# A change to a kernel

A Trainium2 kernel in raw Bass. Each change is traced through the code before it is run; then its result is given, and at the end why.

## The inputs

From the reference program:

~~~python
kernel_name = 'mk_xattn_seq_d1_seqx_r4_d6b856'
~~~

The reference program's inputs, by name, type and shape:

~~~text
x: float32 [16, 256, 320]
ctx_2048: float32 [16, 256, 512]
fside_Bx4x4_0: float32 [16, 4, 4]
L0_xattn_w_q: float32 [320, 320]
L0_xattn_w_k: float32 [512, 320]
L0_xattn_w_v: float32 [512, 320]
L0_xattn_w_k_ip: float32 [512, 320]
L0_xattn_w_v_ip: float32 [512, 320]
L0_xattn_w_out: float32 [320, 320]
L0_xattn_b_out: float32 [320]
~~~

## The kernel

This version passes the check below. Parts that the changes do not touch are left out, as marked.

~~~python
import numpy as np
import concourse.bass as bass
from concourse import mybir
from contextlib import ExitStack
B, S, D, C = 16, 256, 320, 512
H, DH = 20, 16
NIP = 4
KEYS = 256
TEXT = KEYS - 2 * NIP
NSP = KEYS - TEXT
GRID = 16
NEG = -10000.0
PAIRS = H // 2
GB = 2
GROUPS = B // GB
GT = GB * S
QUADS = H // 4
OC = -(-H // 8)
SCALE = DH ** -0.5
P = 128
XC, CC = 3, C // P
OT = S // P
MT_ROWS = [128, 128, 64]
TAIL = MT_ROWS[2]
VW = 2 * D
HEAD = 64
MASKS = 1 + NIP
KINDS = 4
MAX_AT = (7, 15)
HALF = PAIRS // 2
SLOTS = 3
TILES = 10
LONE = 15
LAST_HOST = B - 5
def xattn(nc, x, xT, ctxT, ctx_sp, bbox, wq, wk, wv, wk_ip, wv_ip, wo, bias, grid, kaux, vones, out):
    f32, f32r = mybir.dt.float32, mybir.dt.float32r
    ALU = mybir.AluOpType
    ACT = mybir.ActivationFunctionType
    AX = mybir.AxisListType
    q_parts = nc.dram_tensor("q_parts", [2, D, B * S], f32, kind="Internal").ap()
    k_parts = nc.dram_tensor("k_parts", [2, D, B * KEYS], f32, kind="Internal").ap()
    v_rows = nc.dram_tensor("v_rows", [B, 2, P, D], f32, kind="Internal").ap()
    v_sp_rows = nc.dram_tensor("v_sp_rows", [B, NSP, D], f32, kind="Internal").ap()
    aux_rows = nc.dram_tensor("aux_rows", [B, 2 * DH, S], f32, kind="Internal").ap()
    max_rows = nc.dram_tensor("max_rows", [2, 32, S], f32, kind="Internal").ap()
    kaux_rows = nc.dram_tensor("kaux_rows", [2 * DH, KEYS], f32, kind="Internal").ap()
    ctx = ExitStack()
    with ctx:
        def sb(name, shape, dt=f32):
            return ctx.enter_context(nc.sbuf_tensor(name, shape, dt))
        def sem(name):
            return ctx.enter_context(nc.semaphore(name))
# ... lines 53 to 59 left out
        x_all = sb("x_all", [P, 6 * S])
        out_sb = sb("out_sb", [P, OT, D])
        wo_sb = sb("wo_sb", [P, OC, D])
        bias_sb = sb("bias_sb", [P, D])
# ... lines 64 to 91 left out
        def c_raw(g, h):
            cols = o_all[:, at:at + 2 * GT] if g < 2 and h == 1 else raw[:, 0:2 * GT]
            return cols.rearrange("p (c n) -> p c n", c=2)
        def x_raw(g):
            cols = o_all[:, 0:XC * GT] if g < 2 else raw[:, :]
            return cols.rearrange("p (c n) -> p c n", c=XC)
# ... lines 98 to 104 left out
        ksp_parts = o_turned[:, 0:2 * XC * P].bitcast(f32r).rearrange("p (s m n) -> p s m n", s=2, m=XC)
        x_res = x_all[:, 0:2 * OT * D].rearrange("p (u t n) -> p u t n", u=2, t=OT)
        parts = x_all[0:B * NIP, :].rearrange("p (k n) -> p k n", k=6)
        grid_sb, inside, box_mask, dummy_mask = parts[:, 0:2, :], parts[:, 2, :], parts[:, 3, :], parts[0:B, 4, :]
        box_sum = text_mask[0:B * NIP, 2:2 + B]
        def bank(name, n):
            return ctx.enter_context(nc.psum_tensor(name, [P, n * 512], f32))
# ... lines 112 to 115 left out
        def double(b):
            return b == 0 or b - 1 > LAST_HOST
        def score_both(b, p):
            if double(b) and p % 2:
                return score_t[:, :] if b == 0 else score_q[:, 1024:2048]
            return score_q[:, 0:1024]
        def score_bank(b, p, e):
            return score_both(b, p)[:, 512 * e:512 * e + 512]
        def key_bank(b, p):
            return score_q[:, 0:1024] if b == B - 1 and p % 2 else score_t[:, :]
        def out_bank(b, t):
            return score_t[:, 0:D] if b == B - 1 and t else pj[:, 0:D]
        def score_pair(b, p):
            return score_both(b, p).rearrange("p (e t n) -> p e t n", e=2, t=2)
        lone_banks = [pj[:, :], pv[:, :], score_t[:, 0:512], score_t[:, 512:1024], score_q[:, 1536:2048]]
        host_banks = [score_q[:, 1024:1536], score_q[:, 1536:2048]]
        def tile_bank(n):
            return lone_banks[n % 5] if n < LONE else host_banks[n % 2]
        ksp_out = [score_q[:, 0:P], score_q[:, 512:512 + P], score_q[:, 0:P]]
        vsp_psum = score_q[:, 1024:1024 + D]
        covered = score_q[0:B, 512 + P:512 + P + S]
        ld = {n: sem("loaded_" + n) for n in ("sp", "wkip", "wvip", "wq", "wk", "wv", "small", "boxes")}
        w_high = sem("w_high")
        w_low = sem("w_low")
        x_loaded, c_loaded = sem("x_loaded"), [sem("c_loaded0"), sem("c_loaded1")]
        x_high, c_high = sem("x_high"), sem("c_high")
        x_split, c_split = sem("x_split"), sem("c_split")
        x_tail = sem("x_tail")
        tile_ready = sem("tile_ready")
        hi_done, lo_done = sem("hi_done"), sem("lo_done")
        tail_step = sem("tail_step")
        v_evac = sem("v_evac")
        qk_stored = [sem(f"qk_stored{r}") for r in range(3)]
        v_stored = [sem("v_stored0"), sem("v_stored1")]
        ksp_ready, ksp_hi, ksp_lo = sem("ksp_ready"), sem("ksp_hi"), sem("ksp_lo")
        ksp_stored = sem("ksp_stored")
        vsp_ready, vsp_done = sem("vsp_ready"), sem("vsp_done")
        sp_stored = sem("sp_stored")
        preset, mask_step, mask_done = sem("preset"), sem("mask_step"), sem("mask_done")
        covered_ready = sem("covered_ready")
        kaux_stored, kaux_loaded = sem("kaux_stored"), sem("kaux_loaded")
        aux_stored = sem("aux_stored")
        stack_loaded = [sem(f"stack_loaded{w}") for w in range(3)]
        v_loaded, v_spread = sem("v_loaded"), sem("v_spread")
        vsp_loaded = [sem("vsp_loaded0"), sem("vsp_loaded1")]
        xr_loaded = [sem("xr_loaded0"), sem("xr_loaded1")]
        sq_ready, max_done = sem("sq_ready"), sem("max_done")
        rows_turned = sem("rows_turned")
        rows_stored = sem("rows_stored")
        rows_loaded = [sem("rows_loaded0"), sem("rows_loaded1")]
        st_ready, exp_done = sem("st_ready"), sem("exp_done")
        pv_ready, o_evac = sem("pv_ready"), sem("o_evac")
        turned, inv_done, scaled = sem("turned"), sem("inv_done"), sem("scaled")
        biased = sem("biased")
        o_added = sem("o_added")
        o_ready = sem("o_ready")
        out_ready, out_done, out_stored = sem("out_ready"), sem("out_done"), sem("out_stored")
        def wide(w, s):
            return w[:, :, 2 * P * s:2 * P * s + 2 * P]
        def narrow(w, s):
            return w[:, :, 4 * P + TAIL * s:4 * P + TAIL * s + TAIL]
        def need(eng, s, value):
            if not isinstance(value, int) or value > 0:
                eng.wait_ge(s, value)
        def values_of(par, kind, h):
            return v_cur[:, par, kind, 2 * DH * h:2 * DH * (h + 1)]
        def slots(par, kind):
            r = v_cur[:, par, kind, :].rearrange("p (h s n) -> p h s n", h=H, s=2)
            return r[:, :, 0, :], r[:, :, 1, :]
        def q_cols(w, p, e, a, n):
            return q_stacks[w][HEAD * e:HEAD * e + HEAD, p * S + a:p * S + a + n]
        def k_cols(w, p, e, a, n):
            return k_stacks[w][HEAD * e:HEAD * e + HEAD, p * KEYS + a:p * KEYS + a + n]
        def rows_of(stack, kind):
            return stack[kind::KINDS, :].rearrange("p (a n) -> p a n", a=PAIRS).bitcast(f32)
        def turned_blocks(n):
            k = n % SLOTS
            return o_turned[:, k * 2 * S:(k + 1) * 2 * S].rearrange("p (j n) -> p j n", n=32)
        slot = lambda u, p: (PAIRS * u + p) % 4
        def there(b):
            return 0 <= b < B
        def hosted(t):
            return -1 <= t <= LAST_HOST
        def tile_due(t, p):
            if p % 2:
                return None
            n = 5 * (t + 4) + p // 2 - 1
            return n if (hosted(t) if p else hosted(t - 1)) else None
        def tile_freed(eng, n):
            g, j = n // TILES, n % TILES
            if 3 <= j < 7:
                eng.wait_ge(v_evac, 4 * g + j - 2)
            else:
                eng.wait_ge(lo_done, 6 * g + (j if j < 3 else j - 4) + 1)
        block = ctx.enter_context(nc.Block())
        @block.sync
        def _(sp):
            def rows(a):
                return a.rearrange("(c p) n -> p c n", p=P)
            def load_wq():
                sp.dma_start(wq_raw[:, 0:2, :], rows(wq[0:256, :])).then_inc(ld["wq"], 16)
                for at in (0, 64):
                    sp.dma_start(wq_raw[at:at + 64, 2, :], wq[256:320, :]).then_inc(ld["wq"], 16)
            def load_c(g, h):
                if g < 2:
                    need(sp, c_split, 2 * g + h - 1)
                elif h == 0:
                    need(sp, x_tail, g if g > 2 else 0)
                    sp.wait_ge(c_split, 2 * g)
                else:
                    sp.wait_ge(c_split, 2 * g + 1)
                sp.dma_start(c_raw(g, h), rows(ctxT[h * 256:h * 256 + 256, g * GT:(g + 1) * GT]))\
                    .then_inc(c_loaded[h], 16)
            def load_x(g):
                need(sp, x_tail, g)
                if g >= 2:
                    sp.wait_ge(c_split, 2 * g + 2)
                cols = slice(g * GT, (g + 1) * GT)
                sp.dma_start(x_raw(g)[:, 0:2, :], rows(xT[0:256, cols])).then_inc(x_loaded, 16)
                for at in (0, 64):
                    sp.dma_start(x_raw(g)[at:at + 64, 2, :], xT[256:320, cols]).then_inc(x_loaded, 16)
            def store_tile(n):
                g, j = n // TILES, n % TILES
                if 3 <= j < 7:
                    t = j - 3
                    sp.wait_ge(v_evac, 4 * g + t + 1)
                    dst = v_rows.rearrange("b k p n -> (b k) p n")[2 * GB * g + t]
                    sp.dma_start(dst, v_out[:, t % 2, :]).then_inc(v_stored[t % 2], 16)
                else:
                    store_qk(g, j if j < 3 else j - 4)
# ... lines 246 to 258 left out
            def store_rows(b, h):
                sp.wait_ge(rows_turned, 2 * b + h + 1)
                sp.dma_start(max_rows[h].rearrange("r (t i n) -> i r t n", t=2, i=4),
                             row_buf[:, h, :].rearrange("p (t n) -> p t n", t=2)).then_inc(rows_stored, 16)
            def load_rows(b, h):
                sp.wait_ge(rows_stored, 16 * (2 * b + h + 1))
                dst = q_stacks[b % 3][2 * DH - 1::2 * DH, h * HALF * S:(h + 1) * HALF * S]
                sp.dma_start(dst.rearrange("p (a n) -> p a n", a=HALF).bitcast(f32),
                             max_rows[h][0:4 * HALF, :].rearrange("(a x) n -> x a n", x=4)).then_inc(rows_loaded[h], 16)
            sp.dma_start(wk_raw, rows(wk)).then_inc(ld["wk"], 16)
            for h in range(2):
# ... lines 270 to 278 left out
            def load_small():
                sp.dma_start(wo_sb[:, :, :], rows(wo)).then_inc(ld["small"], 16)
                sp.dma_start(bias_sb[:, :], bias.broadcast_to([P, D])).then_inc(ld["small"], 16)
            def load_q(b, j):
                src = q_parts[j // 2, :, b * S:(b + 1) * S].rearrange("(a er) n -> er a n", a=PAIRS)
                sp.dma_start(rows_of(q_stacks[b % 3], j), src).then_inc(stack_loaded[b % 3], 16)
            def load_aux(b):
                sp.dma_start(rows_of(q_stacks[b % 3], KINDS - 1),
                             aux_rows[b].unsqueeze(1).broadcast_to([2 * DH, PAIRS, S])).then_inc(stack_loaded[b % 3], 16)
            def load_k(b, j):
                src = k_parts[j % 2, :, b * KEYS:(b + 1) * KEYS].rearrange("(a er) n -> er a n", a=PAIRS)
                sp.dma_start(rows_of(k_stacks[b % 3], j), src).then_inc(stack_loaded[b % 3], 16)
            def load_stack_k(b):
                for r in range(3):
                    sp.wait_ge(qk_stored[r], 32 * (2 * (b // GB) + 1))
                for j in range(3):
                    load_k(b, j)
            def load_stack_q(b):
                for r in range(3):
                    sp.wait_ge(qk_stored[r], 32 * (2 * (b // GB) + 2))
                for j in range(3):
                    load_q(b, j)
                load_aux(b)
            def load_values(b):
                for r in range(2):
                    sp.wait_ge(v_stored[r], 32 * (b // GB + 1))
                need(sp, v_spread, 2 * b)
                sp.dma_start(v_stage[:, :, :], v_rows[b].rearrange("k p n -> p k n")).then_inc(v_loaded, 16)
                sp.dma_start(slots(b % 2, 2)[0][P - NSP:P], v_sp_rows[b].rearrange("p (h n) -> p h n", h=H))\
                    .then_inc(vsp_loaded[b % 2], 16)
            def load_residual(b):
                sp.dma_start(x_res[:, b % 2, :, :], rows(x[b * S:(b + 1) * S, :])).then_inc(xr_loaded[b % 2], 16)
            def store_out(b):
                sp.wait_ge(out_done, OT * (b + 1))
                sp.dma_start(rows(out[b * S:(b + 1) * S, :]), out_sb[:, :, :]).then_inc(out_stored, 16)
            def lone(first, last):
                for n in range(first, last):
                    store_tile(n)
# ... lines 317 to 330 left out
            def batch(t):
                host, next_, ahead = hosted(t), there(t + 1), there(t + 2)
                g = (t + 4) // 2
                if t >= 0:
                    load_rows(t, 1)
                if hosted(t - 1) or t == -1:
                    store_tile(5 * (t + 4) - 1)
                if host and t % 2 == 0:
                    load_x(g)
                if host and t % 2 and g + 1 < GROUPS:
                    load_c(g + 1, 0)
                if ahead:
                    need(sp, st_ready, PAIRS * t)
                    load_stack_k(t + 2)
                if next_:
                    need(sp, pv_ready, QUADS * t)
                    load_values(t + 1)
                if there(t - 2):
                    store_out(t - 2)
                if t >= 0:
                    load_residual(t)
                if host:
                    store_tile(5 * (t + 4))
                if ahead:
                    load_stack_q(t + 2)
                if next_:
                    store_rows(t + 1, 0)
                if host:
                    store_tile(5 * (t + 4) + 1)
                if next_:
                    load_rows(t + 1, 0)
                if host and t % 2 and g + 1 < GROUPS:
                    load_c(g + 1, 1)
                if host:
                    store_tile(5 * (t + 4) + 2)
                    store_tile(5 * (t + 4) + 3)
                if next_:
                    store_rows(t + 1, 1)
            for t in range(-1, B):
                batch(t)
            store_out(B - 2)
            for t in range(OT):
                sp.wait_ge(out_done, OT * (B - 1) + t + 1)
                at = (B - 1) * S + t * P
                sp.dma_start(out[at:at + P, :], out_sb[:, t, :]).then_inc(out_stored, 16)
            sp.wait_ge(out_stored, 16 * (B - 1 + OT))
        @block.gpsimd
        def _(pool):
            pool.dma_start(boxes[:, :], bbox).then_inc(ld["boxes"], 16)
            pool.dma_start(grid_sb, grid).then_inc(ld["boxes"], 16)
            pool.dma_start(kaux_rows, kaux).then_inc(kaux_stored, 16)
            pool.dma_start(text_mask[:, :], vones).then_inc(ld["boxes"], 16)
            pool.memset(v_cur[:, :, 2, :], 0.0).then_inc(preset, 1)
            pool.memset(max_cols[:, :, :, :].bitcast(f32), 0.0).then_inc(preset, 1)
            pool.memset(zeros[:, :], 0.0).then_inc(preset, 1)
            pool.memset(o_norm_t[:, :, :, :], 0.0).then_inc(preset, 1)
            pool.wait_ge(ld["boxes"], 48)
            pool.wait_ge(preset, 4)
            aux_of = aux_rows.rearrange("b (e r) n -> b e r n", e=2)
            for e in range(2):
                pool.dma_start(aux_of[:, e, MASKS:DH, :], zeros[:, :].unsqueeze(1).broadcast_to(
                    [B, DH - MASKS, S])).then_inc(aux_stored, 16)
            pool.wait_ge(mask_done, 1)
            for e in range(2):
                pool.dma_start(aux_of[:, e, 1:MASKS, :], box_mask).then_inc(aux_stored, 16)
                pool.dma_start(aux_of[:, e, 0, :], dummy_mask).then_inc(aux_stored, 16)
            pool.wait_ge(w_low, 3)
            for par in range(2):
                pool.memset(slots(par, 0)[1], 1.0).then_inc(preset, 1)
                pool.wait_ge(preset, 5 + 3 * par)
                for kind in (1, 2):
                    pool.tensor_scalar(slots(par, kind)[1], slots(par, 0)[1], text_mask[:, kind - 1:kind], None,
                                       ALU.mult).then_inc(preset, 1)
            pool.wait_ge(ld["wvip"], 16)
            pool.wait_ge(kaux_stored, 16)
            for w in range(3):
                pool.dma_start(rows_of(k_stacks[w], KINDS - 1),
                               kaux_rows.unsqueeze(1).broadcast_to([2 * DH, PAIRS, KEYS])).then_inc(kaux_loaded, 16)
            for m, r in enumerate(MT_ROWS):
                pool.wait_ge(ksp_lo, m + 1)
                for s in range(2):
                    pool.dma_start(k_parts[s, m * P:m * P + r, :].rearrange("p (b n) -> p b n", b=B)[:, :, TEXT:KEYS],
                                   ksp_parts[0:r, s, m, :].rearrange("p (b n) -> p b n", b=B).bitcast(f32))\
                        .then_inc(ksp_stored, 16)
            pool.wait_ge(vsp_done, 1)
            pool.dma_start(v_sp_rows.rearrange("b p n -> (b p) n"), vsp_out[:, :]).then_inc(sp_stored, 16)
            def spread_values(b):
                pool.wait_ge(v_loaded, 16 * (b + 1))
                need(pool, pv_ready, QUADS * (b - 1))
                for kind in range(2):
                    pool.tensor_copy(slots(b % 2, kind)[0], v_stage[:, kind, :].rearrange("p (h n) -> p h n", h=H))\
                        .then_inc(v_spread, 1)
            def normalise(b):
                u = b % 2
                pool.wait_ge(xr_loaded[u], 8 * (b - u) + 16)
                pool.tensor_tensor(x_res[:, u, :, :], x_res[:, u, :, :],
                                   bias_sb[:, :].unsqueeze(1).broadcast_to([P, OT, D]), ALU.add).then_inc(biased, 1)
                for k in range(QUADS):
                    n = QUADS * b + k
                    out = turned_blocks(n)[:, :, 0:DH]
                    if k == 2 and b + 1 < B:
                        spread_values(b + 1)
                    pool.wait_ge(inv_done, n + 1)
                    pool.tensor_tensor(out, out, inv_cols[:, n % SLOTS, :].unsqueeze(2).broadcast_to(
                        [P, 2 * S // 32, DH]), ALU.mult).then_inc(scaled, 1)
                    pool.wait_ge(scaled, n + 1)
                    need(pool, o_ready, OC * (b - 1) + k // 2 + 1)
                    half = (k % 2) * DH
                    pool.tensor_tensor(o_norm_t[:, k // 2, :, half:half + DH], out[:, 0:S // 32, :],
                                       out[:, S // 32:, :], ALU.add).then_inc(o_added, 1)
            spread_values(0)
            pool.wait_ge(ld["small"], 32)
            for b in range(B):
                normalise(b)
        @block.scalar
        def _(act):
            def high(dst, src, loaded, value):
                act.wait_ge(loaded, value)
                nc.scalar.activation(dst, src, ACT.Copy).then_inc(w_high, 1)
            def split_c(g, h):
                if h == 0:
                    need(act, tile_ready, TILES * (g - 1) + 7)
                act.wait_ge(c_loaded[h], 16 * (g + 1))
                nc.scalar.activation(c_hi[:, 2 * h:2 * h + 2, :], c_raw(g, h), ACT.Copy).then_inc(c_high, 1)
            def split_x(g):
                act.wait_ge(x_loaded, 48 * (g + 1))
                need(act, tile_ready, TILES * g)
                nc.scalar.activation(x_hi[:, :, :], x_raw(g), ACT.Copy).then_inc(x_high, 1)
            def tile(n):
                g, j = n // TILES, n % TILES
                act.wait_ge(tile_ready, n + 1)
                if 3 <= j < 7:
                    t = j - 3
                    need(act, v_stored[t % 2], 16 * (2 * g + t // 2))
                    out, src = v_out[:, t % 2, :], tile_bank(n)[:, 0:D]
                    if t % 2:
                        nc.scalar.activation(out, src, ACT.Copy, scale=text_mask[:, 0:1]).then_inc(v_evac, 1)
                    else:
                        nc.scalar.activation(out, src, ACT.Copy).then_inc(v_evac, 1)
                else:
                    j = j if j < 3 else j - 4
                    r = MT_ROWS[j % 3]
                    need(act, qk_stored[j % 3], 32 * (2 * g + j // 3))
                    nc.scalar.activation(qk_out[0:r, j % 3, 0, :], tile_bank(n)[0:r, :], ACT.Copy).then_inc(hi_done, 1)
            def high_parts(w, raw, loaded, value):
                act.wait_ge(loaded, value)
                nc.scalar.activation(wide(w, 0), raw[:, :, 0:2 * P], ACT.Copy)
                nc.scalar.activation(narrow(w, 0), raw[:, :, 2 * P:D], ACT.Copy).then_inc(w_high, 1)
            high_parts(wk_hl, wk_raw, ld["wk"], 16)
            for h in range(2):
                split_c(0, h)
            tile(0)
            split_x(0)
            high(wv_hl[:, 0], wv_raw, ld["wv"], 16)
            high_parts(wq_hl, wq_raw, ld["wq"], 48)
            tile(1)
            tile(2)
            high(sp_ctx_hl[:, 0], sp_raw, ld["sp"], 16)
            high(wkip_hl[:, 0], wkip_raw, ld["wkip"], 16)
            high(wvip_hl[:, 0], wvip_raw, ld["wvip"], 16)
            for n in range(3, 5):
                tile(n)
            for m, r in enumerate(MT_ROWS):
                act.wait_ge(ksp_ready, m + 1)
                nc.scalar.activation(ksp_parts[0:r, 0, m, :], ksp_out[m][0:r, :], ACT.Copy).then_inc(ksp_hi, 1)
            act.wait_ge(vsp_ready, 1)
            nc.scalar.activation(vsp_out, vsp_psum, ACT.Copy).then_inc(vsp_done, 1)
            for n in range(5, 7):
                tile(n)
            for h in range(2):
                split_c(1, h)
            for n in range(7, 10):
                tile(n)
            tile(10)
            split_x(1)
            for n in range(11, 14):
                tile(n)
            def evacuate(b, k):
                n = QUADS * b + k
                act.wait_ge(pv_ready, n + 1)
                need(act, turned, n + 1 - SLOTS)
                nc.scalar.activation(o_raw[:, n % SLOTS, :], pv[:, :], ACT.Copy).then_inc(o_evac, 1)
            def batch(t):
                g = (t + 4) // 2
                for p in range(PAIRS):
                    if there(t):
                        act.wait_ge(st_ready, PAIRS * t + p + 1)
                        if p % 2 == 0:
                            need(act, pv_ready, QUADS * t + (p - 4) // 2 + 1)
                        nc.scalar.activation(probs[:, slot(t % 2, p), :], key_bank(t, p), ACT.Exp, scale=SCALE)\
                            .then_inc(exp_done, 1)
                    n = tile_due(t, p) if t >= 0 or p else LONE - 1
                    if n is not None:
                        tile(n)
                    for k, off in EVACUATE.get(p, ()):
                        if there(t + off):
                            evacuate(t + off, k)
                    if hosted(t) and t % 2 and g + 1 < GROUPS and p in SPLIT_C_HI:
                        split_c(g + 1, SPLIT_C_HI[p])
                    if hosted(t) and t % 2 == 0 and p == SPLIT_X_HI:
                        split_x(g)
            batch(-1)
            act.wait_ge(sp_stored, 16)
            for t in range(B + 1):
                batch(t)
        @block.vector
        def _(dve):
            steps = [0]
            def then(ins):
                steps[0] += 1
                ins.then_inc(mask_step, 1)
                dve.wait_ge(mask_step, steps[0])
            def box_masks():
                dve.wait_ge(ld["boxes"], 48)
                gx, gy = grid_sb[:, 0, :], grid_sb[:, 1, :]
                side = lambda c: boxes[:, c:c + 1]
                then(nc.vector.tensor_scalar(inside, gx, side(0), None, ALU.is_ge))
                for g, c, op in ((gx, 2, ALU.is_le), (gy, 1, ALU.is_ge), (gy, 3, ALU.is_le)):
                    then(nc.vector.scalar_tensor_tensor(out=inside, in0=g, scalar=side(c), in1=inside,
                                                        op0=op, op1=ALU.mult))
                then(nc.vector.tensor_scalar(box_mask, inside, -NEG / SCALE, NEG / SCALE, ALU.mult, ALU.add))
            def dummy_masks():
                dve.wait_ge(covered_ready, 1)
                nc.vector.tensor_scalar(dummy_mask, covered, 1.0, NEG / SCALE, ALU.min, ALU.mult)\
                    .then_inc(mask_done, 1)
            n_low = [0]
            def low(dst, raw, hi):
                n_low[0] += 1
                dve.wait_ge(w_high, n_low[0])
                nc.vector.tensor_tensor(dst, raw, hi.bitcast(f32), ALU.subtract).then_inc(w_low, 1)
            def split_c(g, h):
                cc = slice(2 * h, 2 * h + 2)
                dve.wait_ge(c_high, 2 * g + h + 1)
                nc.vector.tensor_tensor(c_lo[:, cc, :], c_raw(g, h), c_hi[:, cc, :].bitcast(f32),
                                        ALU.subtract).then_inc(c_split, 1)
            def split_x(g):
                dve.wait_ge(x_high, g + 1)
                nc.vector.tensor_tensor(x_lo[:, :, :], x_raw(g)[:, 0:2, :], x_hi[:, 0:2, :].bitcast(f32),
                                        ALU.subtract).then_inc(x_split, 1)
                nc.vector.tensor_tensor(x_hi[64:128, 2, :], x_raw(g)[64:128, 2, :],
                                        x_hi[64:128, 2, :].bitcast(f32), ALU.subtract).then_inc(x_tail, 1)
            def tile(n):
                g, j = n // TILES, n % TILES
                if 3 <= j < 7:
                    return
                j = j if j < 3 else j - 4
                r = MT_ROWS[j % 3]
                dve.wait_ge(hi_done, 6 * g + j + 1)
                high_part, low_part = qk_out[0:r, j % 3, 0, :].bitcast(f32), qk_out[0:r, j % 3, 1, :]
                if j % 3 == 2:
                    nc.vector.tensor_tensor(tail_rest[:, :], tile_bank(n)[TAIL:P, :], high_part, ALU.subtract)\
                        .then_inc(tail_step, 1)
                    dve.wait_ge(tail_step, 2 * g + j // 3 + 1)
                    nc.vector.tensor_tensor(low_part, tile_bank(n)[0:r, :], tail_rest[:, :], ALU.add)\
                        .then_inc(lo_done, 1)
                else:
                    nc.vector.tensor_tensor(low_part, tile_bank(n)[0:r, :], high_part, ALU.subtract)\
                        .then_inc(lo_done, 1)
            def maxima(b, p):
                h, at = p // HALF, 4 * (p % HALF)
                if at == 0:
                    need(dve, rows_turned, 2 * b + h - 1)
                dve.wait_ge(sq_ready, PAIRS * b + p + 1)
                both = score_pair(b, p)
                nc.vector.tensor_reduce(out=max_cols[:, h, :, at:at + 4:2].rearrange("p t e -> p e t"),
                                        in_=both[:, :, :, 0:TEXT], op=ALU.max, axis=AX.X, negate=True)
                nc.vector.tensor_reduce(out=max_cols[:, h, :, at + 1:at + 4:2].rearrange("p t e -> p e t"),
                                        in_=both[:, :, :, TEXT:KEYS], op=ALU.max, axis=AX.X, negate=True)\
                    .then_inc(max_done, 1)
            def turn(b, h):
                dve.wait_ge(max_done, PAIRS * b + HALF * (h + 1))
                need(dve, rows_stored, 16 * (2 * b + h - 1))
                nc.vector.transpose(row_buf[:, h, :].rearrange("p (t n) -> p t n", t=2),
                                    max_cols[:, h, :, :].bitcast(f32)).then_inc(rows_turned, 1)
            def low_parts(w, raw):
                n_low[0] += 1
                dve.wait_ge(w_high, n_low[0])
                nc.vector.tensor_tensor(wide(w, 1), raw[:, :, 0:2 * P], wide(w, 0).bitcast(f32), ALU.subtract)
                nc.vector.tensor_tensor(narrow(w, 1), raw[:, :, 2 * P:D], narrow(w, 0).bitcast(f32), ALU.subtract)\
                    .then_inc(w_low, 1)
# ... lines 611 to 619 left out
            tile(1)
            tile(2)
            low(sp_ctx_hl[:, 1], sp_raw, sp_ctx_hl[:, 0])
            low(wkip_hl[:, 1], wkip_raw, wkip_hl[:, 0])
            low(wvip_hl[:, 1], wvip_raw, wvip_hl[:, 0])
            for m, r in enumerate(MT_ROWS):
                dve.wait_ge(ksp_hi, m + 1)
                nc.vector.tensor_tensor(ksp_parts[0:r, 1, m, :], ksp_out[m][0:r, :],
                                        ksp_parts[0:r, 0, m, :].bitcast(f32), ALU.subtract).then_inc(ksp_lo, 1)
            for h in range(2):
                split_c(1, h)
            for n in range(7, 10):
                tile(n)
            tile(10)
            split_x(1)
            tile(11)
            tile(12)
            dve.wait_ge(preset, 4)
            def invert(b, k):
                n = QUADS * b + k
                dve.wait_ge(o_evac, n + 1)
                need(dve, o_added, n + 1 - SLOTS)
                nc.vector.transpose(turned_blocks(n), o_raw[:, n % SLOTS, :].rearrange("p (j n) -> p j n", n=32))\
                    .then_inc(turned, 1)
                dve.wait_ge(turned, n + 1)
                nc.vector.reciprocal(inv_cols[:, n % SLOTS, :], turned_blocks(n)[:, :, DH]).then_inc(inv_done, 1)
            def turn_back(b, c):
                dve.wait_ge(o_added, QUADS * b + min(2 * c + 2, QUADS))
                if c == 0:
                    need(dve, out_ready, OT * (b - 1))
                nc.vector.transpose(o_norm[:, b % 2, c, :].rearrange("p (j n) -> p j n", n=32),
                                    o_norm_t[:, c, :, :]).then_inc(o_ready, 1)
            def finish(b, t):
                dve.wait_ge(out_ready, OT * b + t + 1)
                if t == 0:
                    need(dve, out_stored, 16 * b)
                    dve.wait_ge(biased, b + 1)
                nc.vector.tensor_tensor(out_sb[:, t, :], out_bank(b, t), x_res[:, b % 2, t, :], ALU.add)\
                    .then_inc(out_done, 1)
            def batch(t):
                g = (t + 4) // 2
                for p in range(PAIRS):
                    if there(t + 1):
                        maxima(t + 1, p)
                    n = tile_due(t, p) if t >= 0 or p else None
                    if n is not None:
                        tile(n)
                    for c, off in TURN_BACK.get(p, ()):
                        if there(t + off):
                            turn_back(t + off, c)
                    for k, off in INVERT.get(p, ()):
                        if there(t + off):
                            invert(t + off, k)
                    for m, off in FINISH.get(p, ()):
                        if there(t + off):
                            finish(t + off, m)
                    if hosted(t) and t % 2 and g + 1 < GROUPS and p in SPLIT_C_LO:
                        split_c(g + 1, SPLIT_C_LO[p])
                    if hosted(t) and t % 2 == 0 and p == SPLIT_X_LO:
                        split_x(g)
                    if p % HALF == HALF - 1 and there(t + 1):
                        turn(t + 1, p // HALF)
            for t in range(-1, B + 1):
                batch(t)
            finish(B - 1, OT - 1)
        @block.tensor
        def _(pe):
            mm = nc.tensor.matmul
            def three(out, w_hi, w_lo, x_hi_, x_lo_, start, stop):
                mm(out, w_hi, x_hi_, start=start, stop=False)
                mm(out, w_lo, x_hi_, start=False, stop=False)
                return mm(out, w_hi, x_lo_, start=False, stop=stop)
            def wide_tile(out, w, m, c, x_hi_, x_lo_, start, stop):
                cols = slice(m * P, m * P + P)
                mm(out, wide(w, 0)[:, c, cols], x_hi_, start=start, stop=False)
                last = mm(out, wide(w, 1)[:, c, cols], x_hi_, start=False, stop=stop and x_lo_ is None)
                return last if x_lo_ is None else mm(out, wide(w, 0)[:, c, cols], x_lo_, start=False, stop=stop)
            def narrow_tile(out, w, c, x_hi_, x_lo_, start, stop):
                both = lambda: mm(out, w[:, c, 4 * P:4 * P + 2 * TAIL], x_hi_, start=start, stop=stop)
                high_low = lambda: mm(out[0:TAIL, :], narrow(w, 0)[:, c, :], x_lo_, start=False, stop=False)
                if x_lo_ is None:
                    return both()
                if start:
                    both()
                    return high_low()
                high_low()
                return both()
            def k_tile(g, m, out):
                for c in range(CC):
                    if m == 0 and c % 2 == 0:
                        pe.wait_ge(c_split, 2 * g + c // 2 + 1)
                    x_, ends = (c_hi[:, c, :], c_lo[:, c, :]), (c == 0, c == CC - 1)
                    last = wide_tile(out, wk_hl, m, c, *x_, *ends) if m < 2 else narrow_tile(out, wk_hl, c, *x_, *ends)
                last.then_inc(tile_ready, 1)
            def v_tile(g, t, out):
                keys = slice(t * P, t * P + P)
                for c in range(CC):
                    last = three(out[:, 0:D], c_hi[:, c, keys], c_lo[:, c, keys],
                                 wv_hl[:, 0, c, :], wv_hl[:, 1, c, :], c == 0, c == CC - 1)
                last.then_inc(tile_ready, 1)
            def q_tile(g, m, out):
                for c in range(XC):
                    x_, ends = (x_hi[:, c, :], x_lo[:, c, :] if c < 2 else None), (c == 0, c == XC - 1)
                    last = wide_tile(out, wq_hl, m, c, *x_, *ends) if m < 2 else narrow_tile(out, wq_hl, c, *x_, *ends)
                last.then_inc(tile_ready, 1)
            def query_scores(b, p):
                n = PAIRS * b + p
                if p == 0:
                    pe.wait_ge(stack_loaded[b % 3], 112 * (b // 3 + 1))
                    if b == 0:
                        pe.wait_ge(kaux_loaded, 48)
                if p == 0 or not double(b):
                    need(pe, max_done, n)
                elif n - 1 > 0:
                    pe.wait_ge(max_done, n - 1)
                if p == 1 and b == 0:
                    for n_t in (12, 13):
                        tile_freed(pe, n_t)
                if p == 1 and b == LAST_HOST + 2:
                    for back in (1, 2):
                        tile_freed(pe, TILES * GROUPS - back)
                for tile in range(2):
                    for e in range(2):
                        last = mm(score_bank(b, p, e)[:, tile * KEYS:(tile + 1) * KEYS],
                                  q_cols(b % 3, p, e, tile * P, P), k_cols(b % 3, p, e, 0, KEYS), start=True, stop=True)
                last.then_inc(sq_ready, 1)
            def tile(n):
                g, j = n // TILES, n % TILES
                if g < 1 and j in (0, 3, 7):
                    pe.wait_ge(w_low, {0: 1, 3: 2, 7: 3}[j])
                if j == 7:
                    pe.wait_ge(x_tail, g + 1)
                if n < LONE:
                    if n >= 5:
                        tile_freed(pe, n - 5)
                else:
                    tile_freed(pe, n - (1 if n == LONE else 2))
                out = tile_bank(n)
                if j < 3:
                    k_tile(g, j, out)
                elif j < 7:
                    v_tile(g, j - 3, out)
                else:
                    q_tile(g, j - 7, out)
# ... lines 764 to 782 left out
                tile(n)
            special()
            for n in range(5, LONE):
                tile(n)
            pe.wait_ge(ksp_lo, 3)
            pe.wait_ge(vsp_done, 1)
            pe.wait_ge(mask_done, 1)
            def key_scores(b, p):
                if b == 0 and p == 0:
                    pe.wait_ge(max_done, PAIRS)
                if p % HALF == 0:
                    pe.wait_ge(rows_loaded[p // HALF], 16 * (b + 1))
                if b < B - 1 or p == 0:
                    need(pe, exp_done, PAIRS * b + p)
                elif p == 1:
                    pe.wait_ge(max_done, PAIRS * B)
                else:
                    pe.wait_ge(exp_done, PAIRS * b + p - 1)
                both = key_bank(b, p)
                for tile in range(2):
                    for e in range(2):
                        last = mm(both[:, 512 * e + S * tile:512 * e + S * tile + S],
                                  k_cols(b % 3, p, e, tile * P, P), q_cols(b % 3, p, e, 0, S), start=True, stop=True)
                last.then_inc(st_ready, 1)
            def values(b, k):
                u = b % 2
                if k == 0:
                    pe.wait_ge(v_spread, 2 * (b + 1))
                    pe.wait_ge(vsp_loaded[u], 8 * (b - u) + 16)
                need(pe, o_evac, QUADS * b + k)
                pe.wait_ge(exp_done, PAIRS * b + 2 * (k + 1))
                for kind in range(3):
                    tile = min(kind, 1)
                    for t in range(4):
                        a = (t % 2) * 2 * S + tile * S
                        at = S if kind == 2 else 0
                        last = mm(pv[32 * t:32 * t + 32, at:at + S], values_of(u, kind, 4 * k + t),
                                  probs[:, slot(u, 2 * k + t // 2), a:a + S],
                                  start=kind != 1, stop=kind != 0)
                last.then_inc(pv_ready, 1)
            def project_out(b, t, c):
                if t == 0:
                    pe.wait_ge(o_ready, OC * b + c + 1)
                if c == 0:
                    need(pe, out_done, OT * b + (t if b < B - 1 else 0))
                last = mm(out_bank(b, t), o_norm[:, b % 2, c, t * P:t * P + P], wo_sb[:, c, :],
                          start=c == 0, stop=c == OC - 1)
                if c == OC - 1:
                    last.then_inc(out_ready, 1)
            def batch(t):
                if t == 0:
                    pe.wait_ge(ld["small"], 32)
                    for back in range(1, 6):
                        tile_freed(pe, LONE - back)
                    pe.wait_ge(preset, 10)
                for p in range(PAIRS):
                    if there(t):
                        key_scores(t, p)
                    if there(t + 1):
                        query_scores(t + 1, p)
                    for k, off in VALUES.get(p, ()):
                        if there(t + off):
                            values(t + off, k)
                    for m, k in (OUT if t < B else LAST_OUT).get(p, ()):
                        if there(t - 1):
                            project_out(t - 1, m, k)
                    if hosted(t) and p % 2:
                        tile(5 * (t + 4) + p // 2)
            for t in range(-1, B + 1):
                batch(t)
VALUES = {p: [((p - 2) // 2, 0)] for p in range(2, PAIRS, 2)}
VALUES[0] = [(QUADS - 1, -1)]
EVACUATE = {2: [(0, 0)], 4: [(1, 0)], 6: [(2, 0)], 8: [(3, 0)], 0: [(4, -1)]}
INVERT = {3: [(0, 0)], 5: [(1, 0)], 7: [(2, 0)], 9: [(3, 0)], 1: [(4, -1)]}
TURN_BACK = {8: [(0, 0)], 2: [(1, -1)], 4: [(2, -1)]}
OUT = {3: [(0, 0), (0, 1)], 5: [(0, 2)], 9: [(1, 0), (1, 1), (1, 2)]}
LAST_OUT = {3: [(0, 0), (1, 0), (0, 1), (1, 1)], 5: [(0, 2), (1, 2)]}
FINISH = {7: [(0, -1)], 0: [(1, -2)]}
SPLIT_C_HI, SPLIT_C_LO = {5: 0, 8: 1}, {6: 0, 9: 1}
SPLIT_X_HI, SPLIT_X_LO = 7, 8
_INS = ["x", "xT", "ctxT", "ctx_sp", "bbox", "wq", "wk", "wv", "wk_ip", "wv_ip", "wo", "bias",
        "grid", "kaux", "vones"]
def kernel(x, ctx_2048, fside_Bx4x4_0, L0_xattn_w_q, L0_xattn_w_k, L0_xattn_w_v, L0_xattn_w_k_ip,
           L0_xattn_w_v_ip, L0_xattn_w_out, L0_xattn_b_out):
    import numpy as _np
    import concourse.bacc as _bacc
    from concourse import mybir as _mybir
    from concourse.bass_utils import run_bass_kernel_spmd as _run
    f = _np.float32
    ctx = _np.asarray(ctx_2048)
    wo = _np.zeros((2 * OC, 4, DH, D), f)
    wo[:QUADS] = _np.asarray(L0_xattn_w_out).reshape(QUADS, 4, DH, D)
    wo = wo.reshape(OC, 2, 4, DH, D).transpose(0, 2, 1, 3, 4)
    line = _np.arange(GRID, dtype=f) * f(1.0 / (GRID - 1))
    line[-1] = 1
    gy, gx = _np.meshgrid(line, line, indexing="ij")
    kaux = _np.zeros((2, DH, KEYS), f)
    kaux[:, 0, TEXT:TEXT + NIP] = 1
    for j in range(NIP):
        kaux[:, 1 + j, TEXT + NIP + j] = 1
    kaux[:, MAX_AT[0], :TEXT] = 1
    kaux[:, MAX_AT[1], TEXT:] = 1
    kaux = kaux.reshape(2 * DH, KEYS)
# ... lines 886 to 903 left out
    args = [nc.dram_tensor("in_" + n, arrays[n].shape, _mybir.dt.from_np(arrays[n].dtype),
                           kind="ExternalInput").ap() for n in _INS]
    args.append(nc.dram_tensor("out", (B * S, D), _mybir.dt.float32, kind="ExternalOutput").ap())
# ... lines 907 to 910 left out
~~~

## The check

Each version is built for the chip and then run in the instruction-level simulator with its race detector on. The run must end, and the outputs must be finite and agree with the reference within bounds. A version can fail by a data race, a semaphore race, a deadlock, NaN or inf, wrong values, a read of memory that it has not written, or a refusal by the build. The simulator fills memory that was never written with NaN and refuses most reads of bytes that still belong to an earlier tile.

## Change 1, to the kernel above

~~~diff
--- before.py
+++ after.py
@@ -169,6 +169,7 @@
         biased = sem("biased")
         o_added = sem("o_added")
         o_ready = sem("o_ready")
+        out_evac = sem("out_evac")
         out_ready, out_done, out_stored = sem("out_ready"), sem("out_done"), sem("out_stored")
         def wide(w, s):
             return w[:, :, 2 * P * s:2 * P * s + 2 * P]
@@ -192,6 +193,16 @@
             k = n % SLOTS
             return o_turned[:, k * 2 * S:(k + 1) * 2 * S].rearrange("p (j n) -> p j n", n=32)
         slot = lambda u, p: (PAIRS * u + p) % 4
+        def copied(b):
+            return LAST_HOST <= b < B - 1
+        def out_added(eng, b, tiles):
+            n = OT * b + tiles
+            if copied(b) and tiles:
+                eng.wait_ge(out_evac, n - OT * LAST_HOST)
+            elif tiles or not copied(b - 1):
+                need(eng, out_done, n)
+            else:
+                eng.wait_ge(out_evac, n - OT * LAST_HOST)
         def there(b):
             return 0 <= b < B
         def hosted(t):
@@ -420,8 +431,14 @@
                 for kind in range(2):
                     pool.tensor_copy(slots(b % 2, kind)[0], v_stage[:, kind, :].rearrange("p (h n) -> p h n", h=H))\
                         .then_inc(v_spread, 1)
+            def add_residual(b, t):
+                pool.wait_ge(out_evac, OT * (b - LAST_HOST) + t + 1)
+                pool.wait_ge(biased, b + 1)
+                pool.tensor_tensor(out_sb[:, t, :], out_sb[:, t, :], x_res[:, b % 2, t, :], ALU.add).then_inc(out_done, 1)
             def normalise(b):
                 u = b % 2
+                if copied(b - 2):
+                    add_residual(b - 2, 1)
                 pool.wait_ge(xr_loaded[u], 8 * (b - u) + 16)
                 pool.tensor_tensor(x_res[:, u, :, :], x_res[:, u, :, :],
                                    bias_sb[:, :].unsqueeze(1).broadcast_to([P, OT, D]), ALU.add).then_inc(biased, 1)
@@ -438,10 +455,13 @@
                     half = (k % 2) * DH
                     pool.tensor_tensor(o_norm_t[:, k // 2, :, half:half + DH], out[:, 0:S // 32, :],
                                        out[:, S // 32:, :], ALU.add).then_inc(o_added, 1)
+                    if k == 2 and copied(b - 1):
+                        add_residual(b - 1, 0)
             spread_values(0)
             pool.wait_ge(ld["small"], 32)
             for b in range(B):
                 normalise(b)
+            add_residual(B - 2, 1)
         @block.scalar
         def _(act):
             def high(dst, src, loaded, value):
@@ -505,6 +525,11 @@
             split_x(1)
             for n in range(11, 14):
                 tile(n)
+            def copy_out(b, t):
+                act.wait_ge(out_ready, OT * b + t + 1)
+                if t == 0:
+                    act.wait_ge(out_stored, 16 * b)
+                nc.scalar.activation(out_sb[:, t, :], out_bank(b, t), ACT.Copy).then_inc(out_evac, 1)
             def evacuate(b, k):
                 n = QUADS * b + k
                 act.wait_ge(pv_ready, n + 1)
@@ -525,6 +550,9 @@
                     for k, off in EVACUATE.get(p, ()):
                         if there(t + off):
                             evacuate(t + off, k)
+                    for m, off in FINISH.get(p, ()):
+                        if there(t + off) and copied(t + off):
+                            copy_out(t + off, m)
                     if hosted(t) and t % 2 and g + 1 < GROUPS and p in SPLIT_C_HI:
                         split_c(g + 1, SPLIT_C_HI[p])
                     if hosted(t) and t % 2 == 0 and p == SPLIT_X_HI:
@@ -661,6 +689,8 @@
                 for p in range(PAIRS):
                     if there(t + 1):
                         maxima(t + 1, p)
+                    if p % HALF == HALF - 1 and there(t + 1):
+                        turn(t + 1, p // HALF)
                     n = tile_due(t, p) if t >= 0 or p else None
                     if n is not None:
                         tile(n)
@@ -671,14 +701,12 @@
                         if there(t + off):
                             invert(t + off, k)
                     for m, off in FINISH.get(p, ()):
-                        if there(t + off):
+                        if there(t + off) and not copied(t + off):
                             finish(t + off, m)
                     if hosted(t) and t % 2 and g + 1 < GROUPS and p in SPLIT_C_LO:
                         split_c(g + 1, SPLIT_C_LO[p])
                     if hosted(t) and t % 2 == 0 and p == SPLIT_X_LO:
                         split_x(g)
-                    if p % HALF == HALF - 1 and there(t + 1):
-                        turn(t + 1, p // HALF)
             for t in range(-1, B + 1):
                 batch(t)
             finish(B - 1, OT - 1)
@@ -824,7 +852,7 @@
                 if t == 0:
                     pe.wait_ge(o_ready, OC * b + c + 1)
                 if c == 0:
-                    need(pe, out_done, OT * b + (t if b < B - 1 else 0))
+                    out_added(pe, b, t if b < B - 1 else 0)
                 last = mm(out_bank(b, t), o_norm[:, b % 2, c, t * P:t * P + P], wo_sb[:, c, :],
                           start=c == 0, stop=c == OC - 1)
                 if c == OC - 1:
@@ -836,9 +864,11 @@
                         tile_freed(pe, LONE - back)
                     pe.wait_ge(preset, 10)
                 for p in range(PAIRS):
+                    if there(t + 1) and t > LAST_HOST:
+                        query_scores(t + 1, p)
                     if there(t):
                         key_scores(t, p)
-                    if there(t + 1):
+                    if there(t + 1) and t <= LAST_HOST:
                         query_scores(t + 1, p)
                     for k, off in VALUES.get(p, ()):
                         if there(t + off):
~~~

### Trace

1. Hunks in order.
 - New semaphore `out_evac`.
 - Helpers `copied(b)` (true for b = 11..14, since `LAST_HOST` = 11) and `out_added`.
 - Pool: `add_residual(b, t)` adds `x_res` into `out_sb` in place and increments `out_done`. It is called at the start of `normalise(b)` for (b-2, 1), after k == 2 for (b-1, 0), and once at the end for (14, 1).
 - Scalar: `copy_out` moves `out_bank` to `out_sb` and increments `out_evac`, at the `FINISH` positions.
 - Vector: `turn` moves up to just after `maxima`; `finish` is skipped for copied batches.
 - Tensor: `project_out` waits through `out_added`. For t > 11, `query_scores(t+1, p)` is issued before `key_scores(t, p)`.

2. Is each copied tile handled once? `copy_out` runs tile 0 of b in ACT batch b+1 at p = 7 and tile 1 in batch b+2 at p = 0. ACT batches run to 16, so (14, 1) is reached. Pool calls are (11,0) in normalise(12), (11,1) and (12,0) in 13, (12,1) and (13,0) in 14, (13,1) and (14,0) in 15, then (14,1). That makes eight copies and eight adds in the same order. The wait `OT * (b - LAST_HOST) + t + 1` gives 1..8, matching.

3. `out_done` now has two incrementing engines. Can a wait be met by the wrong one? DVE brings it to 22 with finish(10,1). Pool's 23 needs `out_evac` >= 1, and `copy_out(11,0)` first does `act.wait_ge(out_stored, 16 * b)` = 176, which needs `store_out(10)`, itself waiting for 22. Pool makes 23..30. DVE's 31 is finish(15,0), which waits for `out_stored` >= 240, hence `store_out(14)` and 30. PE's last `out_done` wait is 22 for (11,0), issued before `out_ready` 23 can exist. Both handovers are therefore ordered.

4. PSUM bank `pj`. For b = 11, t = 0, `copied(10)` is false, so the wait is `out_done` 22. For (11,1), n = 23 and `out_evac` >= 1. For (12,0), n = 24 and `out_evac` >= 2. For (14,1) the wait is 7. For b = 15, tiles = 0 and `copied(14)` holds, so it is 30 - 22 = 8. Each value is the copy, or for 22 the `finish`, that last read the bank. `out_bank(15, 1)` is `score_t`; `values(15,4)` has already waited for `exp_done` 160 at p = 0 of batch 16, and its last readers are those exps. ACT reads only after `out_ready`, so no engine pair meets in a bank.

5. `out_sb` and `x_res`. ACT writes `out_sb` after the previous store; tile 1 follows tile 0 on the same queue, behind the same wait. Pool reads after `out_evac`, and the store reads after `out_done` 2(b+1). Reading `x_res` on Pool follows `pool.wait_ge(biased, b + 1)`, a completion wait on Pool's own earlier write. The reload of that parity, `load_residual(b+2)`, follows `store_out(b)` on SP. The operands are fp32 in SBUF, legal for GpSimd; the PSUM read stays on ScalarE, which the Trainium skill's PSUM page allows while barring GpSimd.

6. Can the pool order deadlock? `load_residual(13)` sits behind `store_out(11)`, which needs 24, the add of (11,1). `normalise(13)` does that add before `xr_loaded`, so the cycle is avoided. For b = 15, `load_residual(15)` needs `store_out(13)`, 28, made by the add of (13,1) ahead of the same wait. The closing add (14,1) needs ACT batch 16 p = 0, whose `out_ready` 30 comes from PE batch 15 p = 9.

7. Does `copy_out(b,0)` at ACT batch b+1, p = 7 wait on something later than itself? It needs `store_out(b-1)`, hence the add of (b-1,1), at the start of normalise(b+1). Pool reaches there after `inv_done` for (b,4), DVE batch b+1 p = 1, fed by `evacuate(b,4)` at ACT p = 0, which precedes `copy_out` in that slot. The add (b-1,0) inside normalise(b) needs ACT batch b p = 7, earlier still. SP items ahead of that store need `st_ready` 10(b+1) and `pv_ready` 5(b+1), both reached by PE batch b+1 p = 0, and `v_spread` from normalise(b) k = 2, issued before the new add. No cycle forms. For b = 14 the SP store waited for is in batch 15, with the same chain.

8. Does the k = 2 add starve DVE? `invert(b,1)` needs `o_added` 5b-1, Pool k = 3 of b-1, behind an add served by ACT batch b-1 p = 7. `turn_back(b,1)` at batch b+1 p = 2 needs ACT batch b p = 7. Both are earlier work.

9. Moved `turn`. `turn(t+1, 0)` at p = 4 needs `rows_stored` 16(2t+1), stored by SP batch t-1. `turn(t+1, 1)` at p = 9 needs 16(2t+2), the store of (t+1,0) in SP batch t. Ahead of it on SP are, among others, `store_tile(5(t+4))` (for even t a DVE tile at p = 2), `load_stack_q(t+2)` needing tiles up to 5(t+4)-1, `load_c(g+1,0)` needing splits of groups already done, and `store_out(t-2)` needing DVE p = 1 at most. None needs invert(t,3) or `split_c` at p = 9, the work now behind `turn`; `load_c(g+1, 1)` comes after the row store. `maxima` still guards `max_cols` with `rows_turned`, and `turn` still waits for `max_done` before reading.

10. Swapped PE order, t = 12. `query_scores(13,0)` waits for `max_done` 130, produced in DVE batch 11. p = 1 waits for 130 plus tiles 78 and 79, issued in PE batch 11. p = 2 waits for 131, DVE batch 12 p = 0, which follows invert(11,3) and turn(12,1), both resting on batch 11 work. In a middle trip, p = 6 needs `maxima(13,4)`, behind invert(12,0) at p = 3, fed by PE values at p = 2. At t = 15 no query exists, so the order is unchanged. Query banks are `score_q` halves and key scores use `score_t` for t = 12..14, so they are disjoint.

11. Stacks under the swap. Query t+1 needs `load_stack_q(t+1)` from SP batch t-1, which precedes `load_rows(t,0)` that key (t,0) already awaited, so no inversion. `load_stack_k(t+2)` overwrites the stack of t-1 after `st_ready` 10t. `load_rows(t+1,h)` writes only columns whose maxima are complete.

12. The left-out parts (kernel, special, `store_qk`) are not touched; one more semaphore is a small count against the 256 of the core, of which some are reserved. The arithmetic for the copied batches is an fp32 copy followed by an fp32 add. The riskiest access is Pool's in-place add into `out_sb` with the shared `out_done`; `act.wait_ge(out_stored, 16 * b)` together with `out_evac` closes it. The forecast is a pass, with leftover risk in a missed wait cycle.

Verdict before the run: it passes the check (chance of passing: 89 in 100).

### Result

The version passed the check. It also gave the right result on a Trainium2 chip.

## Why change 1 passed

A near version deadlocked:

~~~text
DeadlockException: Deadlock detected!
simulate(): machine quiescent with 5 timeline(s) still parked — deadlock:
  Core 0: SP waits for DVE, DVE waits for SP.
  Core 0: SP is stuck at I-832 (DMACopy, kernel.py:324): out_done (Sem169) is 29 and must be >= 30. DVE I-3769 (TensorTensor, kernel.py:684) would add 1, but comes 1 instruction after I-3768, where DVE is stuck; 1 more instruction would add to it.
  Core 0: DVE is stuck at I-3768 (EventSemaphore, just before kernel.py:684): out_stored (Sem170) is 224 and must be >= 240. SP I-832 (DMACopy, kernel.py:324) would add 16, but SP is stuck at it; 2 more instructions would add to it.
[cut]
~~~

From that version to this one:

~~~diff
--- before.py
+++ after.py
@@ -462,4 +462,5 @@
             for b in range(B):
                 normalise(b)
+            add_residual(B - 2, 1)
         @block.scalar
         def _(act):
~~~

The riskiest place is the end of the new Pool chain. `normalise(b)` adds tile 1 of b-2 at its start, so the loop ending at b = 15 reaches only (13, 1). The copied batches 11 to 14 have eight tiles, and the eighth add, (14, 1), exists only through `add_residual(B - 2, 1)` after the loop.

With that line Pool raises `out_done` from 22 to 30. `store_out(14)` passes `sp.wait_ge(out_done, OT * (b + 1))`, its increment brings `out_stored` to 240, and DVE's `finish(15, 0)` may write `out_sb`.

The near version lacks exactly this line. Its message shows `out_done` at 29 with 30 required on SP, and `out_stored` at 224 (stores 0 to 13) with 240 required on DVE. The increments still outstanding for `out_done` are DVE's two finishes of batch 15, the first behind DVE's own wait. SP and DVE therefore wait on each other for ever.

The rule comes from the code and the message: every copied tile needs its own Pool increment, since `finish` skips those batches. The given version passed the simulator, and separately gave the right result on the chip.

The trace in hindsight. The cause was reached: step 2 counted eight copies and eight adds, with (14, 1) last, and steps 3 and 6 tied it to `out_done` 30 and to `out_ready` 30 behind it.

Step 9 is false in "needs 16(2t+2), the store of (t+1,0) in SP batch t". The count 2t+2 is reached by the store of (t, 1), the last action of SP batch t-1; the store of (t+1, 0) makes 2t+3. The true wait is met earlier, so the SP items step 9 lists ahead of it in batch t do not bear on that wait.

The pass settles the doubt left in step 12 about a missed wait cycle in this program. Steps 4 and 10 take `pj`, `score_t` and `score_q` to be separate PSUM tensors, and step 9 takes the `qk_stored` increments of `store_qk` as given; those lines are left out.

To carry over. When work on some loop iterations moves to another engine at a lag, count its increments through the last iteration against the final waits, and check that the lagging step left after the loop is issued.
